# A change to a kernel

A Trainium2 kernel in Tile. Each change is traced through the code before it is run; then its result is given, and at the end why.

## The inputs

From the reference program:

~~~python
kernel_name = 'mk_gps_d1_gnn_r16_5ec06f'
~~~

The reference program's inputs, by name, type and shape:

~~~text
x: float32 [625, 768]
src: int32 [20625]
dst: int32 [20625]
edge_weight1: float32 [20625, 1]
L0_gnn_W_ah: float32 [768, 768]
L0_gnn_b_ah: float32 [768]
L0_gnn_W0: float32 [768, 768]
L0_gnn_a_src0: float32 [4, 192]
L0_gnn_a_dst0: float32 [4, 192]
L0_gnn_b0: float32 [768]
L0_gnn_W1: float32 [768, 768]
L0_gnn_a_src1: float32 [4, 192]
L0_gnn_a_dst1: float32 [4, 192]
L0_gnn_b1: float32 [768]
L0_gnn_W2: float32 [768, 768]
L0_gnn_a_src2: float32 [4, 192]
L0_gnn_a_dst2: float32 [4, 192]
L0_gnn_b2: float32 [768]
L0_gnn_W_out: float32 [2304, 768]
L0_gnn_b_out: float32 [768]
L0_mix_w_qkv: float32 [768, 2304]
L0_mix_w_proj: float32 [768, 768]
L0_mix_b_proj: float32 [768]
L0_ffn_W1_w: float32 [768, 2304]
L0_ffn_W1_b: float32 [2304]
L0_ffn_W2_w: float32 [768, 768]
L0_ffn_W2_b: float32 [768]
L0_ffn_r_w: float32 [768, 8]
L0_ffn_r_b: float32 [8]
L0_ffn_fc_w: float32 [8, 768, 3072]
L0_ffn_fc_b: float32 [8, 3072]
L0_ffn_proj_w: float32 [8, 3072, 768]
L0_ffn_proj_b: float32 [8, 768]
L0_ffn_ln1_w: float32 [768]
L0_ffn_ln1_b: float32 [768]
L0_ffn_ln2_w: float32 [768]
L0_ffn_ln2_b: float32 [768]
~~~

## The kernel

This version passes the check below. Parts that the changes do not touch are left out, as marked.

~~~python
from contextlib import ExitStack
import concourse.bass as bass
import concourse.tile as tile
from concourse import mybir
from concourse.masks import make_identity
from concourse._compat import with_exitstack
F32 = mybir.dt.float32
F16 = mybir.dt.float16
BF16 = mybir.dt.bfloat16
I32 = mybir.dt.int32
U32 = mybir.dt.uint32
AF = mybir.ActivationFunctionType
OP = mybir.AluOpType
AX = mybir.AxisListType
PSUM = bass.MemoryType.PSUM
DRAM = bass.MemoryType.DRAM
N = 625
D = 768
P = 128
TP = 125
NT = N // TP
NC = D // P
HALF = D // 2
NL = 3
GH = 4
GC = D // GH
NEXP = 8
FF = 4 * D
# ... lines 29 to 34 left out
def kernel_body(ctx: ExitStack, tc: tile.TileContext, a: dict, out: bass.AP):
    nc = tc.nc
    const = ctx.enter_context(tc.tile_pool(name="const", bufs=1))
    xpool = ctx.enter_context(tc.tile_pool(name="xpool", bufs=1))
    fms = ExitStack()
    small = ctx.enter_context(tc.tile_pool(name="small", bufs=4))
    dram = ctx.enter_context(tc.tile_pool(name="dram", bufs=1, space=DRAM))
    fm = fms.enter_context(tc.tile_pool(name="fm", bufs=1))
    wpool = fms.enter_context(tc.tile_pool(name="wpool", bufs=3))
    def big(name, home):
        return fm.tile([P, NC, N], F32, tag=f"big{home}", name=name)
    def big_sums(name, home):
        return big(name, home).rearrange("p k n -> p (k n)")[:, 0:12 * 2 * TP].rearrange("p (i k n) -> p i k n", i=4, k=3)
    def load_w(view, name):
        shape = list(view.shape)
        w = wpool.tile([P, NC * HALF], F32, tag="w", name=name)
        flat = w[:, : shape[1] * shape[2]]
        w3 = flat.rearrange("p (k c) -> p k c", k=shape[1])
        nc.sync.dma_start(w3, view)
        return w3
    def rows(w, c0, c1):
        return w[:, c0:c1].rearrange("(k p) c -> p k c", p=P)
# ... lines 57 to 60 left out
        n = vec.shape[-1]
        t = pool.tile([P, n], F32, tag=name, name=name)
        nc.gpsimd.dma_start(t, vec.partition_broadcast(P))
        return t
    def row_stats(src, name):
        st = small.tile([TP, 2, 6], F32, tag="st", name=f"st_{name}")
        for j in range(2):
            nc.vector.bn_stats(st[:, j, :], src[:, j * HALF:(j + 1) * HALF])
        mv = small.tile([TP, 2], F32, tag="mv", name=f"mv_{name}")
        nc.vector.bn_aggr(mv, st.rearrange("p a b -> p (a b)"))
        ve = small.tile([TP, 1], F32, tag="ve", name=f"ve_{name}")
        nc.vector.tensor_scalar_add(ve, mv[:, 1:2], 1e-5)
        rs = small.tile([TP, 1], F32, tag="rs", name=f"rs_{name}")
        nc.gpsimd.tensor_tensor(rs, ve, mhalf[0:TP, 0:1], OP.pow)
        return mv, rs
    def mm_cm(ps, w, rhs, nk, c0, k0=0, first=True, last=True):
        for k in range(nk):
            for lo, hi in ((0, BANK), (BANK, N)):
                nc.tensor.matmul(
                    ps[:, lo:hi], w[:, k, c0:c0 + P], rhs[:, k0 + k, lo:hi],
                    start=(first and k == 0), stop=(last and k == nk - 1),
                )
    ident = const.tile([P, P], F32, name="ident")
    make_identity(nc, ident)
    mhalf = const.tile([P, NC], F32, name="mhalf")
    nc.vector.memset(mhalf, -0.5)
    esb = ExitStack()
    adj = esb.enter_context(tc.tile_pool(name="adj", bufs=1))
    AT = adj.tile([TP, NT, N], F32, name="AT")
    pse_ = ExitStack()
    psb = pse_.enter_context(tc.tile_pool(name="psb", bufs=4, space=PSUM))
    psm = pse_.enter_context(tc.tile_pool(name="psm", bufs=2, space=PSUM))
    def b1(name):
        return psb.tile([P, BANK], F32, tag="b1", name=name)
    def mm(name):
        return psm.tile([P, 2 * BANK], F32, tag="mm", name=name)
    def blocks(ps):
        return ps[:, 0:NT * P].rearrange("p (t n) -> p t n", t=NT)[:, :, 0:TP]
    es = ExitStack()
    apool = es.enter_context(tc.tile_pool(name="apool", bufs=1, reuse_waits="tile"))
    maskb = apool.tile([TP, NT, N], BF16, name="maskb")
# ... lines 102 to 117 stand in the diff
    far = apool.tile([TP, NJ], F32, name="far")
    nc.gpsimd.iota(far, pattern=[[1, NJ]], base=0, channel_multiplier=0,
                   allow_small_or_imprecise_dtypes=True)
# ... lines 121 to 129 stand in the diff
    def blocks_of(j):
        mid = PER * j + 0.5 * PER
# ... lines 132 to 145 stand in the diff
        nc.vector.tensor_scalar(far, far, float(SPREAD), None, op0=OP.is_gt)
        far_s = small.tile([TP, 1], F32, tag="fs", name="far_s")
        nc.vector.tensor_reduce(far_s, far, AX.X, OP.add)
        ps = b1("psfar")
# ... lines 150 to 159 stand in the diff
        return os_
    def count(ps, b, os_, dst, j, first, last):
        od_ = ohp.tile([TP, TP], F16, tag="od", name=f"od{j}_{b}")
# ... lines 163 to 168 stand in the diff
        nc.vector.tensor_add(far, far, dst_all)
        for b in range(NT):
            ps = mm(f"far{b}")
            for j in range(NJ):
                count(ps, b, sources(j), far, j, j == 0, j == NJ - 1)
            nc.vector.tensor_add(A[:, b, :], A[:, b, :], ps[0:TP, 0:N])
    ab = {}
    def load_vectors(l):
# ... lines 177 to 189 stand in the diff
    AHEAD = 7
    due = {}
    def later(j, fn):
        due.setdefault(j, []).append(fn)
    def adjacency(b, ps):
        nc.vector.tensor_add(A[:, b, :], A[:, b, :], ps[0:TP, 0:N])
        nc.vector.tensor_scalar(maskb[:, b, :], A[:, b, :], 0.5, NEG, op0=OP.is_lt, op1=OP.mult)
        for s0, s1 in ((0, 3), (3, NT)):
            pt = b1(f"psA{b}_{s0}").rearrange("p (s n) -> p s n", s=4)
            for s in range(s0, s1):
                nc.tensor.transpose(pt[0:TP, s - s0, 0:TP], A[:, b, s * TP:(s + 1) * TP], ident[0:TP, 0:TP])
            nc.scalar.copy(AT[:, s0:s1, b * TP:(b + 1) * TP], pt[0:TP, 0:s1 - s0, 0:TP])
    cnt = {}
    def count_edges(j):
        os_ = sources(j)
        for b in blocks_of(j):
            if j == first_of[b]:
                cnt[b] = mm(f"cnt{b}")
            count(cnt[b], b, os_, dst_f, j, j == first_of[b], j == last_of[b])
# ... lines 209 to 217 stand in the diff
                nc.tensor.transpose(pt[:, c - c0, 0:TP], xn[:, c * P:(c + 1) * P], ident[0:TP, 0:TP])
            nc.scalar.copy(xnT[:, c0:c1, t * TP:(t + 1) * TP], pt[:, 0:c1 - c0, 0:TP])
    wa = const.tile([P, NC, 2 * NL * GH], F32, name="wa")
    wal = {}
    def load_fold(n):
        if n >= NL * NC:
            return
        l, k = divmod(n, NC)
        if k == 0:
            load_vectors(l)
        wal[n] = ohp.tile([P, D], F32, tag="wal", name=f"wal{n}", bufs=3)
        nc.sync.dma_start(wal[n], a[f"L0_gnn_W{l}"][k * P:(k + 1) * P, :])
    def fold_vectors(n):
        load_fold(n + 2)
        l, k = divmod(n, NC)
        for s in range(2):
            for h in range(GH):
                jk = ohp.tile([P, GC], F32, tag="jk", name=f"jk{n}{s}{h}", bufs=2)
                col = s * NL * GH + l * GH + h
                nc.vector.tensor_tensor_reduce(
                    jk, wal[n][:, h * GC:(h + 1) * GC], ab[l, s][:, h * GC:(h + 1) * GC],
                    1.0, 0.0, OP.mult, OP.add, wa[:, k, col:col + 1])
    HV = ((0, NH2), (NH2, N))
    def half_product(name, w, c0, hv):
        ps = b1(name)
        lo, hi = HV[hv]
        for k in range(NC):
            nc.tensor.matmul(ps[:, 0:hi - lo], w[:, k, c0:c0 + P], xnT[:, k, lo:hi],
# ... lines 246 to 256 stand in the diff
    wq = a["L0_mix_w_qkv"].rearrange("(k p) (s c) -> p k s c", p=P, s=3)
    mix = {}
    def mixer_slice(c, s, hv, j):
        if s == 0 and hv == 0:
            wt = wpool.tile([P, NC * HALF], F32, tag="w", name=f"wqkv{c}")
            w4 = wt.rearrange("p (s k c) -> p s k c", s=3, k=NC)
            for r in range(3):
                nc.sync.dma_start(w4[:, r], wq[:, :, r, c * P:(c + 1) * P])
            ss = small.tile([P, 2, 2, 2], F32, tag="ss", name=f"ss{c}")
            mix[c] = [w4, ss]
        w4, ss = mix[c][:2]
        lo, hi = HV[hv]
        ps = half_product(f"psq{c}_{s}{hv}", w4[:, s], 0, hv)
        if s == 2:
            later(j + AHEAD, lambda: nc.vector.tensor_mul(yT[:, c, lo:hi], ps, mix[c][4][:, lo:hi]))
            return
        if hv == 0:
            mix[c].append(mxp.tile([P, N], F32, tag="qk", name=f"qk{c}_{s}", bufs=3))
        v = mix[c][2 + s]
        nc.scalar.activation(v[:, lo:hi], ps, AF.Copy, accum_out=ss[:, 1, hv, s:s + 1])
        jq = mxp.tile([P, NH2], BF16, tag="jq", name=f"jq{c}_{s}{hv}", bufs=1)
        nc.scalar.activation(jq[:, 0:hi - lo], v[:, lo:hi], AF.Square, accum_out=ss[:, 0, hv, s:s + 1])
        if s == 1 and hv == 1:
            sx = small.tile([P, 2, 2], F32, tag="sx", name=f"sx{c}")
            rn = small.tile([P, 2], F32, tag="rn", name=f"rn{c}")
            sn = small.tile([P, 2], F32, tag="sn", name=f"sn{c}")
            di = small.tile([P, 1], F32, tag="di", name=f"di{c}")
            cq = small.tile([P, 1], F32, tag="cq", name=f"cq{c}")
            kk = mxp.tile([P, N], F32, tag="kk", name=f"kk{c}", bufs=2)
            mix[c].append(kk)
            def norms():
                nc.vector.tensor_add(sx, ss[:, :, 0, :], ss[:, :, 1, :])
                nc.gpsimd.tensor_tensor(rn, sx[:, 0, :], mhalf[:, 0:2], OP.pow)
                nc.scalar.activation(kk, v, AF.Square, scale=rn[:, 1:2])
            def factor():
                nc.vector.tensor_mul(sn, sx[:, 1, :], rn)
                nc.vector.tensor_scalar(di, sn[:, 0:1], sn[:, 1:2], float(N), op0=OP.mult, op1=OP.add)
                nc.vector.reciprocal(di, di)
                nc.vector.tensor_mul(cq, rn[:, 0:1], di)
                nc.vector.scalar_tensor_tensor(kk, mix[c][2], cq, kk, op0=OP.mult, op1=OP.mult)
            later(j + AHEAD, norms)
            later(j + AHEAD + 2, factor)
    NH = NL * GH
    asd = const.tile([TP, NT, 2 * NH], F32, name="asd")
    as02 = const.tile([TP, NT, NH], F32, name="as02")
    mx = const.tile([TP, NT, NH], F32, name="mx")
    row_d = dram.tile([2 * NH, N], F32, name="row_d")
    asT = apool.tile([2 * NH, N], F32, name="asT")
    def terms(hv):
        lo, hi = HV[hv]
        ps = b1(f"psas{hv}")
        for k in range(NC):
            nc.tensor.matmul(ps[0:2 * NH, 0:hi - lo], wa[:, k, :], x1T[:, k, lo:hi], start=(k == 0), stop=(k == NC - 1))
        nc.scalar.copy(asT[:, lo:hi], ps[0:2 * NH, 0:hi - lo])
    def node_terms():
        nc.gpsimd.dma_start(row_d, asT)
        ps = b1("psad")
        for t in range(NT):
            nc.tensor.transpose(ps[0:TP, t * 2 * NH:(t + 1) * 2 * NH], asT[:, t * TP:(t + 1) * TP],
                                ident[0:2 * NH, 0:2 * NH])
        nc.scalar.copy(asd.rearrange("p t h -> p (t h)"), ps[0:TP, 0:NT * 2 * NH])
        nc.scalar.mul(as02, asd[:, :, 0:NH], 0.2)
    def head_row(p, half):
        row = mxp.tile([TP, N], F32, tag="row", name=f"row{p}_{half}", bufs=3)
        nc.gpsimd.dma_start(row, row_d[p].partition_broadcast(TP))
        return row
    def head_max(p, row, blks):
# ... lines 324 to 330 stand in the diff
    def run_due(j):
        for t in sorted(due):
            if t <= j:
# ... lines 334 to 358 stand in the diff
                terms((j - 84) // 3)
            if j == 90:
                node_terms()
# ... lines 362 to 371 stand in the diff
    assert next(work, None) is None and p0 == NH
    def b_side(b11, b12, b21, b22, t1, t2, t3, t4):
        nc.vector.tensor_sub(t1, b11, b12)
        nc.vector.scalar_tensor_tensor(t2, t1, -1.0, b22, op0=OP.mult, op1=OP.subtract)
        nc.vector.tensor_sub(t3, b12, b22)
        nc.vector.tensor_add(t4, t2, b21)
    def column_sums(wp, t):
        b_side(wp[0][:, 0:3], wp[1][:, 0:3], wp[0][:, 3:6], wp[1][:, 3:6], *(t[:, i] for i in range(4)))
    def node_sums(src, sv):
        a11, a21, a12, a22 = (src[:, 3 * j:3 * j + 3, 2 * TP * i:2 * TP * (i + 1)] for j in range(2) for i in range(2))
        nc.vector.tensor_add(sv[:, 0], a21, a22)
        nc.vector.tensor_add(sv[:, 1], sv[:, 0], a11)
# ... lines 384 to 399 stand in the diff
    adn = asd[:, :, NH:2 * NH]
    nc.vector.tensor_add(mx, mx, adn)
    nc.vector.scalar_tensor_tensor(mx, mx, 0.2, mx, op0=OP.mult, op1=OP.max)
    r12 = const.tile([TP, NT, 2, NH], F32, name="r12")
    for t in range(NT):
# ... lines 405 to 425 stand in the diff
        for k in range(NC):
            nc.tensor.matmul(ps[0:TP, 0:HALF], src[:, k, t * TP:(t + 1) * TP], w[:, k, :],
                             start=(first and k == 0), stop=(last and k == NC - 1))
    def h_tile(u, t):
        home = h_homes.pop(0)
        h = gp.tile([TP, 2, GC + 1], F32, tag=f"h{home}", name=f"h{u}_{t}")
        nc.gpsimd.memset(h[:, :, GC:GC + 1], 1.0)
        hs[u, t] = (h, home)
        return h[:, :, 0:GC]
    def layer_h(l):
        w = [load_w(rows(a[f"L0_gnn_W{l}"], g * HALF, (g + 1) * HALF), f"wg{l}{g}") for g in range(2)]
        t23 = wpool.tile([P, NC * HALF], F32, tag="w", name=f"tg{l}").rearrange("p (i k c) -> p i k c", i=2, k=3)
        t4 = gp.tile([P, 3, HALF], F32, tag="t4", name=f"t4{l}")
        ts = (t1_x, t23[:, 0], t23[:, 1], t4)
        p1, al = [], []
        def two(x):
            return x.rearrange("p (a b) -> p a b", a=2)
        def product(ps, st, mv, first):
            for k in range(3):
                nc.tensor.matmul(ps, st(k), mv(k), start=(first and k == 0), stop=(k == 2), skip_group_check=True)
        def of_x(r, c, i):
            return lambda k: x1T[:, 3 * c + k, (2 * r + i) * TP:(2 * r + i + 1) * TP]
        def of_sums(s_, i):
            return lambda k: sums1[:, s_ - 2, k, i * TP:(i + 1) * TP]
        def of_w(r, g):
            return lambda k: w[g][:, 3 * r + k, :]
        def of_t(n):
            return lambda k: ts[n - 1][:, k, :]
        def left():
            b_side(w[0][:, 0:3], w[1][:, 0:3], w[0][:, 3:6], w[1][:, 3:6], *ts)
            for i in range(2):
                al.append(b1(f"alh{l}{i}")[0:TP, 0:HALF])
                product(al[i], of_x(0, 0, i), of_w(0, 0), True)
                p1.append(gp.tile([TP, HALF], F32, tag="p1", name=f"p1h{l}{i}", bufs=2))
                nc.scalar.copy(p1[i], al[i])
            for i in range(2):
                product(al[i], of_x(0, 1, i), of_w(1, 0), False)
                nc.scalar.copy(h_tile(2 * l, i), two(al[i]))
        def last():
            for g in range(2):
                ps = b1(f"psh{l}{g}")
                plain_block(ps, NT - 1, x1T, w[g])
                nc.scalar.copy(h_tile(2 * l + g, NT - 1), two(ps[0:TP, 0:HALF]))
        def rest(i):
            be, ga, de = (b1(f"{nm}h{l}{i}")[0:TP, 0:HALF] for nm in ("be", "ga", "de"))
# ... lines 471 to 474 left out
            nc.scalar.copy(c22, two(ga))
            product(de, of_sums(3, i), of_t(3), True)
            nc.vector.tensor_add(c22, c22, c12)
            nc.vector.tensor_sub(c22, two(de), c22)
            product(de, of_x(1, 1, i), of_t(4), False)
            nc.vector.tensor_sub(c21, two(de), c12)
            product(ga, of_sums(4, i), of_w(1, 1), False)
            nc.vector.tensor_add(c12, two(ga), c12)
        return left, last, lambda: rest(0), lambda: rest(1)
    def head_p(p):
        rb = gp.tile([TP, 2, N], F32, tag="rb", name=f"rb{p}", bufs=2)
        nc.gpsimd.dma_start(rb, rT_d[:, p, :].partition_broadcast(TP))
        pts = []
        for t in range(NT):
            u1 = gp.tile([TP, N], F32, tag="u1", name=f"u{p}_{t}", bufs=2)
            pt = gp.tile([TP, N], F32, tag="pt", name=f"pt{p}_{t}", bufs=10)
            nc.scalar.activation(u1, rb[:, 0, :], AF.Identity, bias=asd[:, t, p:p + 1])
            nc.vector.scalar_tensor_tensor(pt, rb[:, 1, :], as02[:, t, p:p + 1], u1, op0=OP.add, op1=OP.max)
            nc.scalar.activation(pt, pt, AF.Exp)
            nc.vector.scalar_tensor_tensor(pt, pt, 1.0, AT[:, t, :], op0=OP.min, op1=OP.mult)
            pts.append(pt)
        return pts
    def head_agg(p, pts, node):
        u, hd = divmod(p, 2)
        for i in range(NT):
            ps = b1(f"psg{p}_{i}")
            for s in range(NT):
                nc.tensor.matmul(ps[0:TP, 0:GC + 1], pts[s][:, i * TP:(i + 1) * TP], hs[u, s][0][:, hd, :],
                                 start=(s == 0), stop=(s == NT - 1))
            den = small.tile([TP, 1], F32, tag="den", name=f"den{p}_{i}")
            nc.vector.tensor_scalar_add(den, ps[0:TP, GC:GC + 1], 1e-16)
            nc.vector.reciprocal(den, den)
            nc.scalar.activation(node[i][:, hd * GC:(hd + 1) * GC], ps[0:TP, 0:GC], AF.Copy, scale=den)
    def unit_out(u, node):
        l, g = divmod(u, 2)
        if g == 0:
            nodeT[l] = big(f"nodeT{l}", (0, 2, 1)[l])
        for j in range(3):
            c = g * 3 + j
            ps = mm(f"psnt{u}_{j}")
            for i in range(NT):
                nc.tensor.transpose(blocks(ps)[:, i, :], node[i][:, j * P:(j + 1) * P], ident[0:TP, 0:TP])
# ... lines 517 to 524 stand in the diff
    for p in range(NH):
        u, hd = divmod(p, 2)
        if hd == 0:
            node = [gp.tile([TP, HALF], F32, tag="node", name=f"node{u}_{t}", bufs=7) for t in range(NT)]
        nxt = head_p(p + 1) if p + 1 < NH else None
        if p % GH == 0 and p // GH + 1 < NL:
            parts = layer_h(p // GH + 1)
        if p // GH + 1 < NL:
            parts[p % GH]()
        head_agg(p, pts, node)
        if hd == 1:
            unit_out(u, node)
            h_homes += [hs[u, t][1] for t in range(NT)]
        pts = nxt
    def row_products(name, pool, src, wp, s_, t, place, between=None):
        def st(blk, k, i):
            if blk[0] == "a":
                r, c = int(blk[1]) - 1, int(blk[2]) - 1
                return src[:, 3 * c + k, (2 * r + i) * TP:(2 * r + i + 1) * TP]
            return s_[:, int(blk[1]) - 1, k, i * TP:(i + 1) * TP]
        def mv(blk, k):
            if blk[0] == "b":
                return wp[int(blk[2]) - 1][:, 3 * (int(blk[1]) - 1) + k, :]
            return t[:, int(blk[1]) - 1, k, :]
        def product(ps, i, sa, sb, first):
            for k in range(3):
                nc.tensor.matmul(ps, st(sa, k, i), mv(sb, k), start=(first and k == 0), stop=(k == 2),
                                 skip_group_check=True)
        def tmp(nm, i):
            return pool.tile([TP, HALF], F32, tag=nm, name=f"{nm}{i}_{name}", bufs=2)
        def put(tg, ps):
            dst, base = place(*tg)
            nc.vector.tensor_add(dst, ps, base)
        al, p1, m1 = [], [], mm(f"m1_{name}")
        for i in range(2):
            al.append((b1(f"al_{name}") if i == 0 else m1)[0:TP, 0:HALF])
            product(al[i], i, "a11", "b11", True)
            p1.append(tmp("p1", i))
            nc.scalar.copy(p1[i], al[i])
        for i in range(2):
            product(al[i], i, "a12", "b21", False)
# ... lines 566 to 568 left out
        for i in range(2):
            if i == 0:
                be, ga, de = (b1(f"{nm}_{name}")[0:TP, 0:HALF] for nm in ("be", "ga", "de"))
            else:
                m2 = mm(f"m2_{name}")
                be, ga, de = m1[0:TP, BANK:BANK + HALF], m2[0:TP, 0:HALF], m2[0:TP, BANK:BANK + HALF]
# ... lines 575 to 579 left out
            nc.scalar.copy(p5, ga)
# ... lines 581 to 593 left out
    def w_out(l, g, pool=None):
        v = rows(a["L0_gnn_W_out"][l * D:(l + 1) * D, :], g * HALF, (g + 1) * HALF)
        if pool is None:
            return load_w(v, f"wout{g}_{l}")
        w = pool.tile([P, NC, HALF], F32, tag="wr", name=f"wout{g}_{l}", bufs=2)
# ... lines 599 to 605 left out
    wo.append([w_out(1, g, wop) for g in range(2)])
    acc = wop.tile([TP, NT, D], F32, name="acc")
    b_out = bcast_row(wop, a["L0_gnn_b_out"], "b_out")
    def fifth(ls):
        for g in range(2):
            ps = b1(f"pso{g}_{ls[0]}")
            for l in ls:
                plain_block(ps, NT - 1, nodeT[l], wo[l][g], l == ls[0], l == ls[-1])
            cs = slice(g * HALF, (g + 1) * HALF)
            nc.vector.tensor_add(acc[:, NT - 1, cs], ps[0:TP, 0:HALF], acc[:, NT - 1, cs] if ls[0] else b_out[0:TP, cs])
    sums = big_sums("sums", 3)
    for l in range(NL):
        tw = wop.tile([P, 4, 3, HALF], F32, tag="tw", name=f"tw{l}", bufs=1)
        column_sums(wo[l], tw)
        node_sums(nodeT[l], sums)
        if l == 1:
            wo.append([w_out(2, 0), w_out(2, 1)])
        def place(t, g, l=l):
            cs = slice(g * HALF, (g + 1) * HALF)
            return acc[:, t, cs], (acc[:, t, cs] if l else b_out[0:TP, cs])
        row_products(f"o{l}", wop, nodeT[l], wo[l], sums, tw, place, (lambda: fifth([0])) if l == 0 else None)
    def to_cm(src, dst, t, name):
        ps = mm(name)
        p6 = ps[:, 0:NC * P].rearrange("p (c n) -> p c n", c=NC)
        for c in range(NC):
            nc.tensor.transpose(p6[:, c, 0:TP], src[:, c * P:(c + 1) * P], ident[0:TP, 0:TP])
        nc.scalar.copy(dst[:, :, t * TP:(t + 1) * TP], p6[:, :, 0:TP])
    xlT = big("xlT", 0)
    def next_rows(t):
        nc.vector.scalar_tensor_tensor(xs[:, t, :], acc[:, t, :], 0.0, xs[:, t, :], op0=OP.max, op1=OP.add)
        mv, rs = row_stats(xs[:, t, :], f"l{t}")
        xl = wop.tile([TP, D], F32, tag="xl", name=f"xl{t}", bufs=4)
        nc.vector.tensor_scalar(xl, xs[:, t, :], mv[:, 0:1], rs, op0=OP.subtract, op1=OP.mult)
# ... lines 639 to 647 left out
    b_qk = bcast_row(fp, a["L0_ffn_W1_b"][0:2 * D], "b_qk")
# ... lines 649 to 654 left out
    qk = fp.tile([TP, NT, 2 * D], F32, name="qk_rows")
    scr = dram.tile([D, N], F32, name="scr")
    def sums_of_columns(name):
        return fp.tile([P, 4 * 3 * HALF], F32, tag="tv", name=name)
    def qk_rows(g):
        w = [load_w(rows(a["L0_ffn_W1_w"], (g + 2 * i) * HALF, (g + 2 * i + 1) * HALF), f"w1_{g + 2 * i}") for i in range(2)]
# ... lines 661 to 664 left out
        def place(t, i):
            cs = slice((g + 2 * i) * HALF, (g + 2 * i + 1) * HALF)
            return qk[:, t, cs], b_qk[0:TP, cs]
        def last_block():
            for i in range(2):
                ps = b1(f"psqk{g}{i}")
                plain_block(ps, NT - 1, xlT, w[i])
                dst, base = place(NT - 1, i)
                nc.vector.tensor_add(dst, ps[0:TP, 0:HALF], base)
        row_products(f"qk{g}", fp, xlT, w, sums, tw, place, last_block)
    prob = {}
    def scores(c):
        ps = b1(f"pss{c}")
        for t in range(NT):
            nc.tensor.matmul(ps[:, 0:P], qk[:, t, c * P:(c + 1) * P], qk[:, t, D + c * P:D + (c + 1) * P],
                             start=(t == 0), stop=(t == NT - 1))
        sc = prob[c] = fp.tile([P, P], F32, tag="sc", name=f"sc{c}", bufs=NC)
        nc.vector.scalar_tensor_tensor(sc, ps[:, 0:P], float(N) ** -0.5, hmask, op0=OP.mult, op1=OP.add)
        nm = small.tile([P, 1], F32, tag="nm", name=f"nm{c}")
        nc.vector.tensor_reduce(nm, sc, AX.X, OP.max, negate=True)
        sm = small.tile([P, 1], F32, tag="sm", name=f"sm{c}")
        nc.scalar.activation(sc, sc, AF.Exp, bias=nm, accum_out=sm)
        nc.vector.reciprocal(sm, sm)
        nc.vector.tensor_scalar_mul(sc, sc, sm)
    def turn(c):
        pt = b1(f"pst{c}")
        nc.tensor.transpose(pt[:, 0:P], prob[c], ident)
        scT = prob[c] = fp.tile([P, P], F32, tag="scT", name=f"scT{c}", bufs=NC)
        nc.scalar.copy(scT, pt[:, 0:P])
    def values(c):
        g, cc = divmod(c, 3)
        if cc == 0:
            wv[g] = load_w(rows(a["L0_ffn_W1_w"], 2 * D + g * HALF, 2 * D + (g + 1) * HALF), f"w1v{g}")
        ps = mm(f"psvt{c}")
        mm_cm(ps, wv[g], xlT, NC, cc * P)
        nc.scalar.activation(vT[:, c, :], ps[:, 0:N], AF.Identity, bias=bcol[:, B_V + c:B_V + c + 1])
    def weigh(c):
        po = mm(f"psoa{c}")
# ... lines 703 to 707 left out
    o2 = scr.rearrange("c n -> (c n)").rearrange("(n c) -> n c", c=D)
    o2T = big("o2T", 1)
    def back(t):
        orow = fp.tile([TP, D], F32, tag="rowt", name=f"orow{t}", bufs=3)
# ... lines 712 to 723 left out
    w2 = [load_w(rows(a["L0_ffn_W2_w"], 0, HALF), "w2_0")]
    orow = {}
    for c in range(NC):
# ... lines 727 to 730 left out
        if c == 3:
            w2.append(load_w(rows(a["L0_ffn_W2_w"], HALF, D), "w2_1"))
# ... lines 733 to 742 left out
    nc.vector.tensor_tensor(rww, rw, bcol[:, LN1W:LN1W + NC].to_broadcast([P, NC, NEXP]), OP.mult)
    r_sums = const.tile([1, 2, NEXP], F32, name="r_sums")
    ps = b1("psrs")
    for s in range(2):
        for k in range(NC):
            lhs, rhs = ((ones_col, rww), (bcol[:, LN1B + k:LN1B + k + 1], rw))[s]
# ... lines 749 to 751 left out
    def all_mean(v, n, name, bank=b1):
        ps = bank(f"psam_{name}")
# ... lines 754 to 757 left out
    def global_norm(stats, shift, wc, bc, ntot, name):
        mv = small.tile([P, 2], F32, tag="gmv", name=f"gmv_{name}")
        nc.vector.bn_aggr(mv, stats.rearrange("p a b -> p (a b)"))
        nc.vector.tensor_sub(mv[:, 0:1], mv[:, 0:1], shift)
        nc.vector.scalar_tensor_tensor(mv[:, 1:2], mv[:, 0:1], mv[:, 0:1], mv[:, 1:2], op0=OP.mult, op1=OP.add)
        am = all_mean(mv, 2, name)
        gv = small.tile([P, 1], F32, tag="gv", name=f"gv_{name}")
        nc.vector.scalar_tensor_tensor(gv, am[:, 0:1], am[:, 0:1], am[:, 1:2], op0=OP.mult, op1=OP.subtract)
        nc.vector.tensor_scalar(gv, gv, -ntot / (ntot - 1.0), 1e-12, op0=OP.mult, op1=OP.add)
        gr = small.tile([P, 1], F32, tag="gr", name=f"gr_{name}")
        nc.gpsimd.tensor_tensor(gr, gv, mhalf[:, 0:1], OP.pow)
# ... lines 769 to 771 left out
    def scale_bias(gm, gr, wc, bc, name):
        sc_ = small.tile([P, NC], F32, tag="gsc", name=f"gsc_{name}")
        nc.vector.tensor_scalar_mul(sc_, bcol[:, wc:wc + NC], gr)
        bi_ = small.tile([P, NC], F32, tag="gbi", name=f"gbi_{name}")
        nc.vector.tensor_scalar_mul(bi_, sc_, gm)
        nc.vector.tensor_sub(bi_, bcol[:, bc:bc + NC], bi_)
        return sc_, bi_
    hT = big("hT", 2)
# ... lines 780 to 782 left out
    for hv in range(2):
        lo, hi = HV[hv]
        for c in range(NC):
            if hv == 0 and c == 0:
                orow[NT - 1] = back(NT - 1)
            g, cc = divmod(c, 3)
            ps = b1(f"psw2{hv}{c}")
# ... lines 790 to 792 left out
            nc.vector.scalar_tensor_tensor(hT[:, c, lo:hi], ps[:, 0:hi - lo], bcol[:, B_W2 + c:B_W2 + c + 1],
                                           xlT[:, c, lo:hi], op0=OP.add, op1=OP.add)
            nc.vector.bn_stats(st1[:, hv, c, :], hT[:, c, lo:hi])
            if hv == 0 and c == 3:
                to_cm(orow[NT - 1], o2T, NT - 1, f"pso2{NT - 1}")
            if hv == 1:
# ... lines 799 to 803 left out
    gm, gr = global_norm(st1.rearrange("p a b c -> p (a b) c"), shift, LN1W, LN1B, float(N * D), "n1")
    ps_r = b1("psrt")
# ... lines 806 to 812 left out
    nc.vector.scalar_tensor_tensor(lg, r_sums[:, 0, :], ngm, ps_r[0:1, 0:NEXP], op0=OP.mult, op1=OP.add)
    nc.vector.scalar_tensor_tensor(lg, lg, gr[0:1], r_sums[:, 1, :], op0=OP.mult, op1=OP.add)
# ... lines 815 to 821 left out
    for c in range(NC):
        if c in (0, 1, 2, 5):
            nc.scalar.activation(x3[:, c, 0:N], hT[:, c, :], AF.Identity, bias=gbi[:, c:c + 1], scale=gsc[:, c:c + 1])
        else:
            nc.vector.tensor_scalar(x3[:, c, 0:N], hT[:, c, :], gsc[:, c:c + 1], gbi[:, c:c + 1],
                                    op0=OP.mult, op1=OP.add)
# ... lines 828 to 843 left out
    def seven(name, ws, b):
# ... lines 845 to 849 left out
        def bank(nm):
            return psq.tile([P, BANK], F32, tag="q", name=f"{nm}_{name}")
        def tmp(nm):
            return ep.tile([P, NH2], F32, tag=nm, name=f"{nm}_{name}", bufs=2)
# ... lines 854 to 856 left out
        nc.scalar.copy(p1, al[:, 0:NH2])
# ... lines 858 to 862 left out
        nc.scalar.copy(p5, ga[:, 0:NH2])
# ... lines 864 to 877 left out
    def fc_weights(k, f):
        fcw = a["L0_ffn_fc_w"][bass.ds(ex[k], 1), :, :].rearrange("e (k p) f -> p (e k) f", p=P)
        return load_quarters(f"wf{k}_{f}", lambda i, j: fcw[:, 3 * j:3 * j + 3, (f + HF * i) * P:(f + HF * i + 1) * P])
    w_next = fc_weights(0, 0)
    def gates():
# ... lines 883 to 891 left out
        ps = psq.tile([P, BANK], F32, tag="q", name="pstv")
# ... lines 893 to 896 left out
        for k in range(2):
# ... lines 898 to 901 left out
            nc.tensor.transpose(ps[:, 0:NF + NC], er, ident[0:NF + NC, 0:NF + NC])
            ec = mp.tile([P, NF + NC], F32, tag="ec", name=f"ec{k}", bufs=2)
            nc.vector.tensor_copy(ec, ps[:, 0:NF + NC])
            ebc.append(ec)
        pbias = mp.tile([P, NC], F32, name="pbias")
        nc.vector.tensor_scalar_mul(pbias, ebc[0][:, NF:], vals[:, 0:1])
        nc.vector.scalar_tensor_tensor(pbias, ebc[1][:, NF:], vals[:, 1:2], pbias, op0=OP.mult, op1=OP.add)
# ... lines 909 to 917 left out
    for k in range(2):
        prw = a["L0_ffn_proj_w"][bass.ds(ex[k], 1), :, :].rearrange("e (f p) c -> p (e f) c", p=P)
        for u0 in range(0, HF, GU):
            hb = []
            for f in range(u0, u0 + GU):
                w, w_next = w_next or fc_weights(k, f), None
                cs = seven(f"f{k}_{f}", [w], bx)
# ... lines 925 to 928 left out
                h = [ep.tile([P, NH2], F32, tag=f"h{q}", name=f"h{q}_{k}_{f}", bufs=GU + 2) for q in range(4)]
# ... lines 930 to 932 left out
                t = [ep.tile([P, NH2], F32, tag=f"t{q}", name=f"t{q}_{k}_{f}", bufs=GU + 2) for q in (1, 2, 4)]
                b_side(*h, t[0], t[1], h[1], t[2])
                hb.append(dict(zip(("11", "t3", "21", "22", "t1", "t2", "t4"), h + t)))
            bh = {q: (lambda i, q=q: hb[i][q]) for q in hb[0]}
            for c in range(3):
                ws = []
                for g in range(GU // 3):
                    f = u0 + 3 * g
                    ws.append(load_quarters(f"wp{k}_{u0}_{c}_{g}", lambda i, j: prw[:, f + HF * j:f + HF * j + 3, (c + 3 * i) * P:(c + 3 * i + 1) * P]))
                cs = seven(f"p{k}_{u0}_{c}", ws, bh)
                for q in range(4):
                    cc = c + 3 * (q // 2)
                    lo, hi = (0, NH2) if q % 2 == 0 else (NH2, N)
                    nc.vector.scalar_tensor_tensor(zT[:, cc, lo:hi], cs[q][:, 0:hi - lo], vals[:, k:k + 1],
                                                   zT[:, cc, lo:hi], op0=OP.mult, op1=OP.add)
                    if k == 1 and u0 + GU == HF:
                        nc.vector.bn_stats(st2[:, 2 * cc + q % 2, :], zT[:, cc, lo:hi])
                if k == 1 and u0 + GU == HF and c == 0:
                    shift = small.tile([P, 2], F32, tag="gmv", name="gmv_z")
                    nc.vector.bn_aggr(shift, st2[:, 0:2, :].rearrange("p a b -> p (a b)"))
                    shift = all_mean(shift, 2, "z", lambda nm: psq.tile([P, BANK], F32, tag="q", name=nm))[:, 0:1]
# ... lines 954 to 957 left out
    gm, gr = global_norm(st2, shift, LN2W, LN2B, float(N * D), "n2")
    gsc, gbi = scale_bias(gm, gr, LN2W, LN2B, "n2")
    for c in range(NC):
        if c % 2 == 0:
            nc.scalar.activation(zT[:, c, :], zT[:, c, :], AF.Identity, bias=gbi[:, c:c + 1],
                                 scale=gsc[:, c:c + 1])
        else:
            nc.vector.tensor_scalar(zT[:, c, :], zT[:, c, :], gsc[:, c:c + 1], gbi[:, c:c + 1],
                                    op0=OP.mult, op1=OP.add)
    for t in range(NT):
        ps = mm(f"psz{t}").rearrange("p (b n) -> p b n", b=2)
        for c in range(NC):
            nc.tensor.transpose(ps[0:TP, c // 3, (c % 3) * P:(c % 3 + 1) * P], zT[:, c, t * TP:(t + 1) * TP],
                                ident)
        ot = mp.tile([TP, D], F32, tag="fin", name=f"fin{t}", bufs=3)
        nc.vector.tensor_add(ot.rearrange("p (b n) -> p b n", b=2), ps[0:TP, :, 0:HALF],
                             xs[:, t, :].rearrange("p (b n) -> p b n", b=2))
        move_rows(nc.sync, out[t * TP:(t + 1) * TP, :], ot)
_INS = (
    ["x", "src", "dst", "L0_gnn_W_ah", "L0_gnn_b_ah"]
    + [f"L0_gnn_{n}{l}" for l in range(NL) for n in ("W", "a_src", "a_dst", "b")]
    + ["L0_gnn_W_out", "L0_gnn_b_out", "L0_mix_w_qkv", "L0_mix_w_proj", "L0_mix_b_proj"]
# ... lines 980 to 982 left out
def kernel(**inputs):
# ... lines 984 to 995 left out
    out = nc.dram_tensor("out_0_dram", (N, D), F32, kind="ExternalOutput").ap()
# ... lines 997 to 1000 left out
~~~

## The check

Each version is built for the chip and then run in the instruction-level simulator with its race detector on. The run must end, and the outputs must be finite and agree with the reference within bounds. A version can fail by a data race, a semaphore race, a deadlock, NaN or inf, wrong values, a read of memory that it has not written, or a refusal by the build. The simulator fills memory that was never written with NaN and refuses most reads of bytes that still belong to an earlier tile. Tile gives a tile its slot at its first write; tiles of one tag take their slots in the order in which the code first writes them, while other ready work may be reordered; a deadlock over slots is found when the kernel is built.

## Change 1, to the kernel above

~~~diff
--- before.py
+++ after.py
@@ -102,16 +102,23 @@
     ohp = es.enter_context(tc.tile_pool(name="ohp", bufs=6, reuse_waits="tile"))
     mxp = es.enter_context(tc.tile_pool(name="mxp", bufs=1, reuse_waits="tile"))
     NJ = EDGES // TP
+    NJ3 = NJ // 3
     SPREAD = 20
     idx_i = []
     for s, (name, eng) in enumerate((("src", nc.sync), ("dst", nc.scalar))):
-        v = a[name].rearrange("(j p) -> j p", p=TP)
-        idx_i.append([apool.tile([P, TP], I32, name=f"{name}_i0"), apool.tile([NJ - P, TP], I32, name=f"{name}_i1")])
-        eng.dma_start(idx_i[s][0], v[0:P])
-        eng.dma_start(idx_i[s][1], v[P:NJ])
+        idx_i.append(mxp.tile([TP, N], I32, tag="row", name=f"{name}_i", bufs=3)[0:NJ3, 0:3 * TP])
+        eng.dma_start(idx_i[s], a[name].rearrange("(q e) -> q e", q=NJ3))
     xs = xpool.tile([TP, NT, D], F32, name="xs")
-    for t in range(NT):
+    def load_x(t):
         move_rows(nc.scalar if t % 2 else nc.sync, xs[:, t, :], a["x"][t * TP:(t + 1) * TP, :])
+    wah = {}
+    def load_ah(g):
+        wah[g] = load_w(rows(a["L0_gnn_W_ah"], g * HALF, (g + 1) * HALF), f"wah{g}")
+    for t in range(3):
+        load_x(t)
+    load_ah(0)
+    for t in range(3, NT):
+        load_x(t)
     iota = apool.tile([TP, N], F16, name="iota")
     nc.gpsimd.iota(iota, pattern=[[1, N]], base=0, channel_multiplier=0,
                    allow_small_or_imprecise_dtypes=True)
@@ -121,9 +128,13 @@
     A = apool.tile([TP, NT, N], F32, name="A")
     ones_col = const.tile([P, 1], F32, name="ones_col")
     nc.vector.memset(ones_col, 1.0)
-    nc.scalar.activation(A.rearrange("p b n -> p (b n)"), ones_col[0:TP].to_broadcast([TP, NT * N]), AF.Copy, scale=0.0)
-    for b in range(NT):
-        nc.gpsimd.tensor_copy(A[:, b, b * TP:(b + 1) * TP], ident[0:TP, 0:TP])
+    brow = apool.tile([60, P], F32, name="brow")
+    r0 = 0
+    for nm in ("L0_gnn_b_ah", "L0_gnn_b0", "L0_gnn_b1", "L0_gnn_b2", "L0_ffn_W1_b", "L0_ffn_W2_b",
+               "L0_ffn_ln1_w", "L0_ffn_ln1_b", "L0_ffn_ln2_w", "L0_ffn_ln2_b"):
+        v = a[nm] if nm != "L0_ffn_W1_b" else a[nm][2 * D:3 * D]
+        nc.gpsimd.dma_start(brow[r0:r0 + NC, :], v.rearrange("(c p) -> c p", p=P))
+        r0 += NC
     src_f = apool.tile([TP, NJ], F32, name="src_f")
     dst_f = apool.tile([TP, NJ], F32, name="dst_f")
     PER = N * TP / EDGES
@@ -132,14 +143,19 @@
         return [b for b in range(NT) if b * TP <= mid + SPREAD + 1 and (b + 1) * TP - 1 >= mid - SPREAD - 1]
     last_of = {b: max(j for j in range(NJ) if b in blocks_of(j)) for b in range(NT)}
     first_of = {b: min(j for j in range(NJ) if b in blocks_of(j)) for b in range(NT)}
+    def norm_rows(t):
+        mv, rs = row_stats(xs[:, t, :], f"x{t}")
+        xn = ohp.tile([TP, D], F32, tag="xn", name=f"xn{t}", bufs=3)
+        nc.vector.tensor_scalar(xn, xs[:, t, :], mv[:, 0:1], rs, op0=OP.subtract, op1=OP.mult)
+        return xn
     with tc.manual_schedule(engines={mybir.EngineType.DVE}):
         for s, (name, f) in enumerate((("src", src_f), ("dst", dst_f))):
+            rf = mxp.tile([P, N], F32, tag="kk", name=f"rf{s}", bufs=2)
+            nc.vector.tensor_copy(rf[0:NJ3, 0:3 * TP], idx_i[s])
             ps = b1(f"ps_{name}")
-            for r, n in enumerate((P, NJ - P)):
-                rf = apool.tile([P, TP], F32, tag="rf", name=f"rf{s}{r}", bufs=2)
-                nc.vector.tensor_copy(rf[0:n], idx_i[s][r])
-                nc.tensor.transpose(ps[0:TP, r * P:r * P + n], rf[0:n], ident[0:n, 0:n])
-            nc.vector.tensor_copy(f, ps[0:TP, 0:NJ])
+            for r in range(3):
+                nc.tensor.transpose(ps[0:TP, r * NJ3:(r + 1) * NJ3], rf[0:NJ3, r * TP:(r + 1) * TP], ident[0:NJ3, 0:NJ3])
+            nc.vector.tensor_copy(f.rearrange("p (q r) -> p r q", r=3), ps[0:TP, 0:NJ].rearrange("p (r q) -> p r q", r=3))
         nc.vector.scalar_tensor_tensor(far, far, -PER, dst_f, op0=OP.mult, op1=OP.add)
         nc.vector.tensor_scalar(far, far, -0.5 * PER, None, op0=OP.add)
         nc.vector.scalar_tensor_tensor(far, far, -1.0, far, op0=OP.mult, op1=OP.max)
@@ -150,10 +166,10 @@
         nc.tensor.matmul(ps[0:1, 0:1], far_s, ones_col[0:TP], start=True, stop=True)
         missed = apool.tile([1, 1], I32, name="missed")
         nc.vector.tensor_scalar(missed, ps[0:1, 0:1], 1.0, None, op0=OP.min)
+        xn = [norm_rows(t) for t in range(3)]
         dst_all = apool.tile([TP, NJ], F32, name="dst_all")
         nc.vector.tensor_copy(dst_all, dst_f)
         nc.vector.scalar_tensor_tensor(dst_f, far, -2.0 * N, dst_f, op0=OP.mult, op1=OP.add)
-        stats = [row_stats(xs[:, t, :], f"x{t}") for t in range(2)]
     def sources(j):
         os_ = ohp.tile([TP, N], F16, tag="os", name=f"os{j}")
         nc.vector.tensor_scalar(os_, iota, src_f[:, j:j + 1], None, op0=OP.is_equal)
@@ -163,6 +179,9 @@
         nc.vector.tensor_scalar(od_, iota[:, b * TP:(b + 1) * TP], dst[:, j:j + 1], None, op0=OP.is_equal)
         for lo, hi in ((0, BANK), (BANK, N)):
             nc.tensor.matmul(ps[0:TP, lo:hi], od_, os_[:, lo:hi], start=first, stop=last)
+    nc.scalar.activation(A.rearrange("p b n -> p (b n)"), ones_col[0:TP].to_broadcast([TP, NT * N]), AF.Copy, scale=0.0)
+    for b in range(NT):
+        nc.gpsimd.tensor_copy(A[:, b, b * TP:(b + 1) * TP], ident[0:TP, 0:TP])
     again = nc.values_load(missed[0:1, 0:1], min_val=0, max_val=1)
     with tc.If(again, preferred_fallthrough_block=False):
         nc.vector.tensor_scalar(far, far, 2.0 * N, -2.0 * N, op0=OP.mult, op1=OP.add)
@@ -177,13 +196,6 @@
         for s, nm in enumerate(("a_src", "a_dst")):
             ab[l, s] = apool.tile([P, D], F32, tag=f"ab{s}", name=f"ab{l}{s}", bufs=1)
             nc.gpsimd.dma_start(ab[l, s], a[f"L0_gnn_{nm}{l}"].rearrange("h c -> (h c)").partition_broadcast(P))
-    brow = apool.tile([60, P], F32, name="brow")
-    r0 = 0
-    for nm in ("L0_gnn_b_ah", "L0_gnn_b0", "L0_gnn_b1", "L0_gnn_b2", "L0_ffn_W1_b", "L0_ffn_W2_b",
-               "L0_ffn_ln1_w", "L0_ffn_ln1_b", "L0_ffn_ln2_w", "L0_ffn_ln2_b"):
-        v = a[nm] if nm != "L0_ffn_W1_b" else a[nm][2 * D:3 * D]
-        nc.gpsimd.dma_start(brow[r0:r0 + NC, :], v.rearrange("(c p) -> c p", p=P))
-        r0 += NC
     bcol = const.tile([P, 60], F32, name="bcol")
     B_AH, B_G, B_V, B_W2, LN1W, LN1B, LN2W, LN2B = 0, 6, 24, 30, 36, 42, 48, 54
     b_proj = bcast_row(apool, a["L0_mix_b_proj"], "b_proj")
@@ -209,9 +221,7 @@
             if j == last_of[b]:
                 later(j + AHEAD, lambda b=b: adjacency(b, cnt[b]))
     xnT = big("xnT", 0)
-    def first_rows(t, mv, rs):
-        xn = ohp.tile([TP, D], F32, tag="xn", name=f"xn{t}", bufs=2)
-        nc.vector.tensor_scalar(xn, xs[:, t, :], mv[:, 0:1], rs, op0=OP.subtract, op1=OP.mult)
+    def first_rows(t, xn):
         for c0, c1 in ((0, 4), (4, NC)):
             pt = b1(f"ptx{t}_{c0}").rearrange("p (c n) -> p c n", c=4)
             for c in range(c0, c1):
@@ -246,11 +256,8 @@
                              start=(k == 0), stop=(k == NC - 1))
         return ps[:, 0:hi - lo]
     x1T = big("x1T", 1)
-    wah = {}
     def x1_slice(c, hv):
         g, cc = divmod(c, 3)
-        if g not in wah:
-            wah[g] = load_w(rows(a["L0_gnn_W_ah"], g * HALF, (g + 1) * HALF), f"wah{g}")
         ps = half_product(f"psx1_{c}{hv}", wah[g], cc * P, hv)
         nc.scalar.activation(x1T[:, c, HV[hv][0]:HV[hv][1]], ps, AF.Relu, bias=bcol[:, B_AH + c:B_AH + c + 1])
     yT = big("yT", 2)
@@ -324,7 +331,7 @@
         for i in blks:
             jk = mxp.tile([TP, N], BF16, tag="jm", name=f"jm{p}_{i}", bufs=1)
             nc.vector.tensor_tensor_reduce(jk, row, maskb[:, i, :], 1.0, -3e38, OP.add, OP.max, mx[:, i, p:p + 1])
-    work = [(lambda j, c=c, hv=hv: x1_slice(c, hv)) for g in range(2) for hv in range(2) for c in range(3 * g, 3 * g + 3)]
+    work = [(lambda j, c=c, hv=hv: x1_slice(c, hv)) for hv in range(2) for c in range(NC)]
     work += [(lambda j, c=c, s=s, hv=hv: mixer_slice(c, s, hv, j))
              for c in range(NC) for s in range(3) for hv in range(2)]
     work = iter(work)
@@ -334,25 +341,27 @@
                 for fn in due.pop(t):
                     fn()
     with tc.manual_schedule(engines={mybir.EngineType.DVE}):
-        for t in range(NT - 1):
-            if t + 1 == len(stats):
-                stats.append(row_stats(xs[:, t + 1, :], f"x{t + 1}"))
-            first_rows(t, *stats[t])
+        for t in range(3):
+            first_rows(t, xn[t])
+        pb = b1("pb")
+        nc.tensor.transpose(pb[:, 0:60], brow, ident[0:60, 0:60])
+        nc.scalar.copy(bcol, pb[:, 0:60])
+        load_ah(1)
+        for i in range(3):
+            next(work)(0)
+        first_rows(3, norm_rows(3))
+        n_done = 3
         p0, rowt = 0, {}
         for j in range(NJ):
             count_edges(j)
             run_due(j)
             if j == 1:
-                first_rows(NT - 1, *stats[NT - 1])
-                pb = b1("pb")
-                nc.tensor.transpose(pb[:, 0:60], brow, ident[0:60, 0:60])
-                nc.scalar.copy(bcol, pb[:, 0:60])
+                first_rows(NT - 1, norm_rows(NT - 1))
                 load_fold(0)
                 load_fold(1)
-            if j >= 4 and j % 3 == 1:
-                w = next(work, None)
-                if w:
-                    w(j)
+            if n_done < 48 and j >= 2 + (n_done - 3) * 158 // 45:
+                next(work)(j)
+                n_done += 1
             if 10 <= j < 10 + 4 * NL * NC and j % 4 == 2:
                 fold_vectors((j - 10) // 4)
             if j in (84, 87):
@@ -362,10 +371,10 @@
             if 92 <= j < 92 + 4 * NT and j % 4 == 0:
                 t = (j - 92) // 4
                 nc.vector.tensor_add(xs[:, t, :], xs[:, t, :], b_proj[0:TP])
-            if j >= last_of[2] + AHEAD and (j - last_of[2] - AHEAD) % 4 == 0 and p0 < NH:
-                head_max(p0, rowt.pop(p0), range(3))
+            if j >= 97 and (j - 97) % 4 == 0 and p0 < NH:
+                head_max(p0, rowt.pop(p0), range(2))
                 p0 += 1
-            if j >= last_of[2] and len(rowt) < 3 and p0 + len(rowt) < NH:
+            if j >= 91 and len(rowt) < 3 and p0 + len(rowt) < NH:
                 p = p0 + len(rowt)
                 rowt[p] = head_row(p, 0)
         run_due(NJ + 100)
@@ -384,16 +393,7 @@
         nc.vector.tensor_add(sv[:, 2], a11, a21)
         nc.vector.tensor_add(sv[:, 3], sv[:, 1], a12)
     for p in range(NH):
-        head_max(p, head_row(p, 1), (3, 4))
-    for g in range(2):
-        w = load_w(rows(a["L0_mix_w_proj"], g * HALF, (g + 1) * HALF), f"wproj{g}")
-        for t in range(NT):
-            ps = b1(f"pspr{g}_{t}")
-            for k in range(NC):
-                nc.tensor.matmul(ps[0:TP, 0:HALF], yT[:, k, t * TP:(t + 1) * TP], w[:, k, :],
-                                 start=(k == 0), stop=(k == NC - 1))
-            xd = xs[:, t, g * HALF:(g + 1) * HALF]
-            nc.vector.tensor_add(xd, ps[0:TP, 0:HALF], xd)
+        head_max(p, head_row(p, 1), (2, 3, 4))
     es.close()
     gat = ExitStack()
     gp = gat.enter_context(tc.tile_pool(name="gp", bufs=1, reuse_waits="tile"))
@@ -405,21 +405,6 @@
         nc.vector.tensor_sub(r12[:, t, 0, :], adn[:, t, :], mx[:, t, :])
         nc.vector.scalar_tensor_tensor(r12[:, t, 1, :], adn[:, t, :], 0.2, mx[:, t, :],
                                        op0=OP.mult, op1=OP.subtract)
-    ps = mm("psrT")
-    for t in range(NT):
-        nc.tensor.transpose(blocks(ps)[0:2 * NH, t, :], r12[:, t, :, :].rearrange("p s h -> p (s h)"), ident[0:TP, 0:TP])
-    rT = gp.tile([2 * NH, N], F32, tag="u1", name="rT", bufs=2)
-    nc.vector.tensor_copy(rT.rearrange("p (t n) -> p t n", t=NT), blocks(ps)[0:2 * NH])
-    rT_d = dram.tile([2, NH, N], F32, name="rT_d")
-    nc.gpsimd.dma_start(rT_d.rearrange("s h n -> (s h) n"), rT)
-    big3 = big("sums1", 3).rearrange("p k n -> p (k n)")
-    sums1 = big3[:, 0:9 * 2 * TP].rearrange("p (i k n) -> p i k n", i=3, k=3)
-    t1_x = big3[:, 9 * 2 * TP:9 * 2 * TP + 3 * HALF].rearrange("p (k c) -> p k c", k=3)
-    q11, q21, q12, q22 = (x1T[:, 3 * j:3 * j + 3, 2 * TP * i:2 * TP * (i + 1)] for j in range(2) for i in range(2))
-    nc.vector.tensor_add(sums1[:, 1], q11, q21)
-    nc.vector.tensor_add(q21, q21, q22)
-    nc.vector.tensor_add(sums1[:, 0], q21, q11)
-    nc.vector.tensor_add(sums1[:, 2], sums1[:, 0], q12)
     hs, nodeT = {}, {}
     h_homes = list(range(15))
     def plain_block(ps, t, src, w, first=True, last=True):
@@ -517,8 +502,32 @@
             b = B_G + l * NC + c
             nc.scalar.activation(nodeT[l][:, c, :].rearrange("p (t n) -> p t n", t=NT), blocks(ps),
                                  AF.Relu, bias=bcol[:, b:b + 1])
+    for g in range(2):
+        w = load_w(rows(a["L0_mix_w_proj"], g * HALF, (g + 1) * HALF), f"wproj{g}")
+        for t in range(NT):
+            ps = b1(f"pspr{g}_{t}")
+            for k in range(NC):
+                nc.tensor.matmul(ps[0:TP, 0:HALF], yT[:, k, t * TP:(t + 1) * TP], w[:, k, :],
+                                 start=(k == 0), stop=(k == NC - 1))
+            xd = xs[:, t, g * HALF:(g + 1) * HALF]
+            nc.vector.tensor_add(xd, ps[0:TP, 0:HALF], xd)
+    big3 = big("sums1", 3).rearrange("p k n -> p (k n)")
+    sums1 = big3[:, 0:9 * 2 * TP].rearrange("p (i k n) -> p i k n", i=3, k=3)
+    t1_x = big3[:, 9 * 2 * TP:9 * 2 * TP + 3 * HALF].rearrange("p (k c) -> p k c", k=3)
+    q11, q21, q12, q22 = (x1T[:, 3 * j:3 * j + 3, 2 * TP * i:2 * TP * (i + 1)] for j in range(2) for i in range(2))
+    nc.vector.tensor_add(sums1[:, 1], q11, q21)
+    nc.vector.tensor_add(q21, q21, q22)
+    nc.vector.tensor_add(sums1[:, 0], q21, q11)
+    nc.vector.tensor_add(sums1[:, 2], sums1[:, 0], q12)
     parts = layer_h(0)
     parts[0]()
+    ps = mm("psrT")
+    for t in range(NT):
+        nc.tensor.transpose(blocks(ps)[0:2 * NH, t, :], r12[:, t, :, :].rearrange("p s h -> p (s h)"), ident[0:TP, 0:TP])
+    rT = gp.tile([2 * NH, N], F32, tag="u1", name="rT", bufs=2)
+    nc.vector.tensor_copy(rT.rearrange("p (t n) -> p t n", t=NT), blocks(ps)[0:2 * NH])
+    rT_d = dram.tile([2, NH, N], F32, name="rT_d")
+    nc.gpsimd.dma_start(rT_d.rearrange("s h n -> (s h) n"), rT)
     pts = head_p(0)
     for part in parts[1:]:
         part()
~~~

### Trace

1. The hunks in order.
 - Index loads: two I32 tiles per list in `apool` become one `mxp` tile of tag "row", viewed `[0:NJ3, 0:3*TP]`. `load_x` and `load_ah` appear, and `wah0` (tag "w", 3 slots) is loaded among the x rows.
 - The `brow` DMAs move up, and the A fill moves down to just before `tc.If`.
 - `rf` moves to tag "kk" (2 slots). There are three transposes per list and a permuted copy into `f`.
 - `norm_rows` makes `xn`, tag "xn", 2 to 3 slots. Three are made before the If.
 - `x1_slice` no longer loads weights, and the work order becomes hv outer, c inner.
 - - The edge loop gets a prologue (three `first_rows`, `pb`, `load_ah(1)`, three work items, `first_rows(3, norm_rows(3))`) and new pacing through `n_done`.
 - Head maxima: blocks 0 and 1 in the loop from j=97, rows from j=91, blocks 2 to 4 afterwards.
 - `wproj` goes after `es.close()`. The x1T sums go just before `layer_h(0)`, and `psrT`/`rT_d` go after `parts[0]()`.

2. Index permutation. Does `f[p, j]` still hold edge j*125+p? Row q of the load holds edges 375q to 375q+374. Transpose r puts edge 375q+125r+p at `ps[p, r*NJ3+q]`. The copy writes `f` viewed "p (q r) -> p r q", so the column is 3q+r and the edge is 125(3q+r)+p. For q=0, r=2 this is column 2, edges 250+p. The mapping is right whenever NJ is a multiple of 3.

3. Is NJ a multiple of 3? `EDGES` is in the lines left out. The printed lines bound it: old work ran to j=4+47*3=145, and the new last trip is 2+44*158//45=156, so NJ is at least 157. The old split `(P, NJ - P)` limits it to 256. The choice of three parts fits 165 (33 edges per node, NJ3=55, EDGES 20625). With 160, two parts of 80 would have been the natural split. 165 is used below.

4. Borrowed slots. Tag "row" is `[TP, N]` at 4 bytes, and the view needs 55 partitions by 375 elements, so it fits. There are 3 slots: two index tiles, then row 0 in the third; row 1 reuses an index slot whose only reader is `tensor_copy(rf..., idx_i[s])`, before the If. Tag "kk" has rf0 and rf1; kk0 is first written by `norms`, long after the transposes read rf0. The transpose operands are F32 with `ident[0:55, 0:55]`, start at partition 0 and go to PSUM. The DVE copy has one PSUM input and a 4-byte SBUF output. All are legal.

5. Space. Added: one `xn`, 768*4=3072 bytes per partition. Removed: four index tiles of 500 bytes and two `rf` of 500, which is 3000 raw, or 3072 if each is padded to 512. The growth is 72 bytes at most.

6. A. The zero fill on ACT and the identity copies on Pool now follow the definition of `count`. Does any reader come earlier? The first readers are the If's `tensor_add(A...)` and `adjacency`, both later. `ones_col` is set before. The order is kept by Tile's tracked dependences.

7. xn slots under fixed DVE order. xn0 to xn2 take the three slots. `norm_rows(3)` needs xn0 released by six PE transposes, which need "b1" banks that ACT copies empty. None of those waits on a later DVE instruction. xn4, at j=1, needs xn1 released, which is the same case. In `small`, `mv` and `rs` have four slots; the fifth use waits for the first xn, which is done. No cycle arises.

8. Prologue work. The first three items are c=0,1,2 at hv=0 and read `xnT[:, k, 0:NH2]`, while only t=0,1,2 (375 columns) have been written. Is NH2 at most 375? It is defined in omitted lines. `cs[q][:, 0:hi - lo]` and the two halves suggest 313; NH2 must also be at least 313 for the second half to fit `jq`. With 313 the read is covered. The bias reads `bcol`, which `nc.scalar.copy(bcol, pb...)` fills earlier in program order. `brow` has all 60 rows: ten vectors of six.

9. Later x1 items. Item 3 (c=3, hv=0) runs at j=2 with `wah[1]`, loaded in the prologue. Items 4 and 5 run at j=5 and j=9. Item 6 (hv=1) runs at j=2+3*158//45=12, after t=3 in the prologue and t=4 at j=1. All x1 is done by item 11, j=2+28=30, before `terms` at 84. The folds end at n=17, j=78, also before 84.

10. "w" slots. Order: wah0, wah1, wqkv0, then wqkv1 on wah0's slot. wqkv1 starts at item 18, past wah0's last use at item 8. After `wqkv5` follow wproj0, wproj1, wg00, wg01 and tg0, in the same order as before the change.

11. Mixer pacing. Thresholds are 3 or 4 apart. For c=0, s=1 hv=1 is item 15, j=44: norms at 51, factor at 53. s=2 hv=0 is item 16, j=2+13*158//45=47, its multiply at 54, after factor. At the minimum gap of 3 the multiply is at j+10 against j+9, still after. PSUM: the s=2 tiles hold at most two "b1" banks (j to j+7, and the next from j+3 or j+4). The next item comes at least six trips later, at j+6 or j+7. At most one ordinary tile then joins the two held ones, and ACT empties it, so four slots suffice. "qk" has three slots; c1's second tile is five items after c0's item 15, at least 17 trips on, past factor at +9.

12. Loop end. Item 47 runs at j=156, within 165, and `n_done` reaches 48, so `next(work, None) is None` holds. Head maxima run at 97, 101, ..., 141: twelve, so `p0 == NH`. Rows 0 to 2 are fetched at 91, 92 and 93, after `node_terms` at 90.

13. `maskb` at j=97. Blocks 0 and 1 are needed. `last_of[1]` needs mid at most 270, with PER=625/165=3.79, so j=70; adjacency comes at 77. Block 2 would be ready only near 110, and it is now read after `run_due(NJ + 100)`. Together `range(2)` and `(2, 3, 4)` cover all five blocks of `mx`.

14. Moved tail. `wproj` reads `yT` (fm) and `xs` (xpool), neither closed by `es.close()`; `b_proj` was added in the loop. `yT`'s home 2 is next written by nodeT1, later. `tensor_add(q21, q21, q22)` overwrites x1T's block (1,0). `of_x` is called in the printed lines with (0,0), (0,1) and (1,1); lines 471 to 474 are hidden and unchanged. `terms` and its x1T reads are earlier. `sums1` and `t1_x` are bound before `layer_h(0)`.

15. `rT_d`. Its first reader is `head_p(0)`, after the DMA that writes it. `rT` still precedes `u1` tiles in its tag. `psrT` reads `r12`, filled before. The "b1" tiles of `left()` are emptied by ACT, and the "mm" tile of `psrT`, in another pool, does not depend on them.

16. Weighing. No printed line gives a fault. Two hidden constants remain: NJ divisible by 3, where a failure would be a build refusal, and NH2 at most 375, where a failure would be a wrong early read. Both fit the surrounding numbers. The riskiest new access is the prologue read of `xnT` half 0, closed by `for t in range(3): first_rows(t, xn[t])`. The forecast is a pass.

Verdict before the run: it passes the check (chance of passing: 88 in 100).

### Result

The version passed the check.

## Why change 1 passed

A near version read memory that it had not written, or went out of bounds:

~~~text
RuntimeError: Attempt to read data for sbuf tensor bcol_5182 (id: 1691) accessed memory that's uninitialized
~~~

From that version to this one:

~~~diff
--- before.py
+++ after.py
@@ -129,4 +129,11 @@
     ones_col = const.tile([P, 1], F32, name="ones_col")
     nc.vector.memset(ones_col, 1.0)
+    brow = apool.tile([60, P], F32, name="brow")
+    r0 = 0
+    for nm in ("L0_gnn_b_ah", "L0_gnn_b0", "L0_gnn_b1", "L0_gnn_b2", "L0_ffn_W1_b", "L0_ffn_W2_b",
+               "L0_ffn_ln1_w", "L0_ffn_ln1_b", "L0_ffn_ln2_w", "L0_ffn_ln2_b"):
+        v = a[nm] if nm != "L0_ffn_W1_b" else a[nm][2 * D:3 * D]
+        nc.gpsimd.dma_start(brow[r0:r0 + NC, :], v.rearrange("(c p) -> c p", p=P))
+        r0 += NC
     src_f = apool.tile([TP, NJ], F32, name="src_f")
     dst_f = apool.tile([TP, NJ], F32, name="dst_f")
@@ -190,11 +197,4 @@
             ab[l, s] = apool.tile([P, D], F32, tag=f"ab{s}", name=f"ab{l}{s}", bufs=1)
             nc.gpsimd.dma_start(ab[l, s], a[f"L0_gnn_{nm}{l}"].rearrange("h c -> (h c)").partition_broadcast(P))
-    brow = apool.tile([60, P], F32, name="brow")
-    r0 = 0
-    for nm in ("L0_gnn_b_ah", "L0_gnn_b0", "L0_gnn_b1", "L0_gnn_b2", "L0_ffn_W1_b", "L0_ffn_W2_b",
-               "L0_ffn_ln1_w", "L0_ffn_ln1_b", "L0_ffn_ln2_w", "L0_ffn_ln2_b"):
-        v = a[nm] if nm != "L0_ffn_W1_b" else a[nm][2 * D:3 * D]
-        nc.gpsimd.dma_start(brow[r0:r0 + NC, :], v.rearrange("(c p) -> c p", p=P))
-        r0 += NC
     bcol = const.tile([P, 60], F32, name="bcol")
     B_AH, B_G, B_V, B_W2, LN1W, LN1B, LN2W, LN2B = 0, 6, 24, 30, 36, 42, 48, 54
@@ -344,4 +344,7 @@
         for t in range(3):
             first_rows(t, xn[t])
+        pb = b1("pb")
+        nc.tensor.transpose(pb[:, 0:60], brow, ident[0:60, 0:60])
+        nc.scalar.copy(bcol, pb[:, 0:60])
         load_ah(1)
         for i in range(3):
@@ -355,7 +358,4 @@
             if j == 1:
                 first_rows(NT - 1, norm_rows(NT - 1))
-                pb = b1("pb")
-                nc.tensor.transpose(pb[:, 0:60], brow, ident[0:60, 0:60])
-                nc.scalar.copy(bcol, pb[:, 0:60])
                 load_fold(0)
                 load_fold(1)
~~~

The weak place is the prologue. `for i in range(3): next(work)(0)` runs three `x1_slice` calls ahead of the edge loop. Each ends in an ACT Relu with `bias=bcol[:, B_AH + c:B_AH + c + 1]`. The only writer of `bcol` in the printed code is `nc.scalar.copy(bcol, pb[:, 0:60])`. In this version that copy, with its `pb` transpose of `brow`, stands before `load_ah(1)` and the three calls. The tracked read-after-write then orders each bias read behind it.

The near version had the copy only at `if j == 1:`, after the prologue. Its first Relu came earlier in program order than any write, so no dependence existed to wait on. The message, "tensor bcol_5182 ... accessed memory that's uninitialized", names that tile. The reading instruction is not named; likely it is the first prologue slice.

The earlier `brow` loads are not what saves it, since their old place also precedes the prologue. In the kernel before the change the first slice ran at j=4, after the copy at j=1.

The deciding rule, from code and message: Tile orders a read only behind a write already written in the program.

On a chip. No chip run of this version is shown, and a pass in the simulator leaves that open.

The trace in hindsight. Step 8 decided it: it names the `bcol` bias read and the copy that fills it first. Step 16 ranked the `xnT` read as riskier; the near run broke on `bcol`.

Step 11 is loose, though not false, in "at least six trips later, at j+6 or j+7". From the first s=2 item to the next channel is two pacing steps of 158/45, which comes to 7 trips for each of the five channels that have a next one (47 to 54 for the first). The bank conclusion stands, since `run_due(j)` precedes the work.

Steps 3 and 8 rested on left-out `EDGES` and `NH2`; steps 12 and 13 used the guessed 165. The pass settles that NJ divides by 3 and that the early `xnT` read found written columns.

To carry over. When work items are pulled ahead of a loop, list every operand they read, bias columns included, and check that each one's writer was moved ahead of them too.
